# A change to a kernel

A Trainium2 kernel in Tile for eight cores. Each change is traced through the code before it is run; then its result is given, and at the end why.

## The kernel

This version passes the check below.

~~~python
import contextlib
import ml_dtypes
import numpy as np
from concourse import bass, mybir
F32 = mybir.dt.float32
BF = mybir.dt.bfloat16
ACT = mybir.ActivationFunctionType
ALU = mybir.AluOpType
AX = mybir.AxisListType
CORES = [list(range(8))]
CAP = 320.0
KV = 286
NT = 3
def input_shard_spec():
    return {}
def _consts():
    p = np.arange(128)
    ident = np.eye(128, dtype=np.float32)
    tri = (p[:, None] < p[None, :]).astype(np.float32)
    hm = np.stack([p // 8 == j for j in (0, 1, 2, 3, 8, 9, 10, 11)] + [(p // 8) % 8 == j for j in (4, 5, 6, 7)], 1).astype(np.float32)
    cb = np.concatenate([ident, tri, np.ones((128, 128), np.float32), hm], 1)
    inv = (1.0 / 10000.0 ** (np.arange(0, 8, 2, dtype=np.float32) / np.float32(8))).astype(np.float32)
    per = np.zeros((8, 128, 32), np.float32)
    d = np.arange(8)
    sign = np.where(d < 4, -1.0, 1.0).astype(np.float32)
    for r in range(8):
        for h in range(2):
            pos = (h * 1024 + r * 128 + p).astype(np.float32)
            fr = pos[:, None] * inv[d % 4][None, :]
            per[r, :, h * 8:h * 8 + 8] = np.cos(fr)
            per[r, :, 16 + h * 8:24 + h * 8] = np.sin(fr) * sign[None, :]
    low = (np.arange(8)[None, :] < np.arange(8)[:, None]).astype(np.float32)
    low = np.repeat(low[:, None, :, None], 128, 3)
    return cb, per, low
def kernel(tc, ins, outs):
    nc = tc.nc
    V, S, G, T = nc.vector, nc.scalar, nc.gpsimd, nc.tensor
    pid = nc.sync.partition_id()
    cb_np, per_np, low_np = _consts()
    cb_d = nc.inline_tensor(cb_np.astype(ml_dtypes.bfloat16), name="cb_const")
    per_d = nc.inline_tensor(per_np, name="per_const")
    low_d = nc.inline_tensor(low_np.astype(ml_dtypes.bfloat16), name="low_const")
    with contextlib.ExitStack() as es:
        cp = es.enter_context(tc.sbuf_pool(name="cp", bufs=1))
        wk = es.enter_context(tc.sbuf_pool(name="wk", bufs=2))
        ptp = es.enter_context(tc.sbuf_pool(name="ptp", bufs=6))
        qd = es.enter_context(tc.sbuf_pool(name="qd", bufs=3))
        sp = es.enter_context(tc.psum_pool(name="sp", bufs=2))
        op = es.enter_context(tc.psum_pool(name="op", bufs=1))
        gp = es.enter_context(tc.psum_pool(name="gp", bufs=2))
        yp = es.enter_context(tc.psum_pool(name="yp", bufs=1))
        def ct(shape, dt, name):
            return cp.tile(shape, dt, name=name, tag=name)
        def wt(shape, dt, name):
            return wk.tile(shape, dt, name=name, tag=name)
        ctag = ["g"]
        act_free = [True]
        evac2 = [True]
        def pt_(shape, dt, name):
            if ctag[0] == "g":
                return gp.tile(shape, dt, name=name, tag="g")
            return sps_(shape, dt, name) if ctag[0] == "sps" else oacc_(shape, dt, name)
        def oacc_(shape, dt, name):
            t = op.tile([128, 1024 if dt == BF else 512], dt, name=name, tag="oacc")
            return view(t, shape)
        def sps_(shape, dt, name):
            t = sp.tile([128, 2048 if dt == BF else 1024], dt, name=name, tag="sps")
            return view(t, shape)
        def view(t, shape):
            n = int(np.prod(shape[1:]))
            v = t[0:shape[0], 0:n]
            if len(shape) == 3:
                v = v.rearrange("p (a b) -> p a b", b=shape[2])
            elif len(shape) == 4:
                v = v.rearrange("p (a b c) -> p a b c", b=shape[2], c=shape[3])
            elif len(shape) == 5:
                v = v.rearrange("p (a b c d) -> p a b c d", b=shape[2], c=shape[3], d=shape[4])
            return v
        xin = ct([128, 2, 128], BF, "xin")
        nc.sync.dma_start(out=xin[:], in_=ins["L0_attn_x"].rearrange("b (h r p) d -> r p (b h) d", h=2, p=128)[bass.ds(pid, 1)].rearrange("r p h d -> (r p) h d"))
        cbt = ct([128, 396], BF, "cbt")
        S.dma_start(out=cbt[:], in_=cb_d[:, :])
        identb, tri, onesb, hmaskb = cbt[:, 0:128], cbt[:, 128:256], cbt[:, 256:384], cbt[:, 384:396]
        gw = ct([8, 128], BF, "gw")
        S.dma_start(out=gw[:], in_=ins["L0_ffn_gate_W"][:, :])
        ow = ct([128, 128], BF, "ow")
        S.dma_start(out=ow[:], in_=ins["L0_ffn_out_W"][:, :])
        ew = ct([128, 2, 128], BF, "ew")
        S.dma_start(out=ew[:], in_=ins["L0_ffn_expert_W"][0:2, :, :].rearrange("e h d -> h e d"))
        wqkv0 = ct([128, 3, 128], BF, "wqkv0")
        for i, n in enumerate(["Wq", "Wk", "Wv"]):
            nc.sync.dma_start(out=wqkv0[:, i, :], in_=ins["L0_attn_" + n][:, :])
        brow0 = ct([1, 3, 128], BF, "brow0")
        for i, n in enumerate(["bq", "bk", "bv"]):
            S.dma_start(out=brow0[:, i, :], in_=ins["L0_attn_" + n].rearrange("(o n) -> o n", o=1))
        qsc = ct([1, 1], BF, "qsc")
        nc.sync.dma_start(out=qsc[:], in_=ins["L0_attn_qk_scale"].rearrange("a b c d -> (a b c) d"))
        bo_row = ct([1, 2, 128], BF, "bo_row")
        nc.sync.dma_start(out=bo_row[:, 0, :], in_=ins["L0_attn_bo"].rearrange("(o n) -> o n", o=1))
        nc.sync.dma_start(out=bo_row[:, 1, :], in_=ins["L1_attn_bout"].rearrange("(o n) -> o n", o=1))
        per = ct([128, 32], F32, "per")
        nc.sync.dma_start(out=per[:], in_=per_d[bass.ds(pid, 1), :, :].rearrange("a p f -> (a p) f"))
        low = ct([1, 8, 128], BF, "low")
        nc.sync.dma_start(out=low[:], in_=low_d[bass.ds(pid, 1)].rearrange("a o r f -> (a o) r f"))
        wo0 = ct([128, 128], BF, "wo0")
        nc.sync.dma_start(out=wo0[:], in_=ins["L0_attn_Wo"][:, :])
        cen = ct([40, 128], BF, "cen")
        nc.sync.dma_start(out=cen[0:8, :], in_=ins["L1_ffn_group_centroids"][:, :])
        nc.sync.dma_start(out=cen[8:40, :], in_=ins["L1_ffn_expert_centroids"][:, :])
        eb_row = ct([1, 32], BF, "eb_row")
        nc.sync.dma_start(out=eb_row[:], in_=ins["L1_ffn_bias"].rearrange("(o n) -> o n", o=1))
        w1 = ct([128, 3, 128], BF, "w1")
        nc.sync.dma_start(out=w1[:], in_=ins["L1_attn_Wqkv"].rearrange("(s p) i -> p s i", p=128))
        brow1 = ct([1, 3, 128], BF, "brow1")
        nc.sync.dma_start(out=brow1[:], in_=ins["L1_attn_bqkv"].rearrange("(o s n) -> o s n", o=1, s=3))
        wo1 = ct([128, 128], BF, "wo1")
        nc.sync.dma_start(out=wo1[:], in_=ins["L1_attn_Wout"][:, :])
        sgw = ct([128, 256], BF, "sgw")
        suw = ct([128, 256], BF, "suw")
        sdw = ct([128, 2, 128], BF, "sdw")
        nc.sync.dma_start(out=sgw[:], in_=ins["L1_ffn_sg"][:, :])
        nc.sync.dma_start(out=suw[:], in_=ins["L1_ffn_su"][:, :])
        nc.sync.dma_start(out=sdw[:], in_=ins["L1_ffn_sd"].rearrange("(p c) d -> p c d", c=2))
        wgt = ct([128, 32, 256], BF, "wgt")
        wut = ct([128, 32, 256], BF, "wut")
        wdt = ct([128, 32, 2, 128], BF, "wdt")
        mhalf = ct([128, 1], F32, "mhalf")
        G.memset(mhalf[:], -0.5)
        onesf = ct([1, 128], F32, "onesf")
        G.memset(onesf[:], 1.0)
        xs = [ct([128, 128], F32, "x%d" % h) for h in range(2)]
        for h in range(2):
            V.tensor_copy(xs[h][:], xin[:, h, :])
        identf = ct([128, 128], F32, "identf")
        G.tensor_copy(identf[:], identb)
        kvs = [[ct([128, KV], BF, "kv%d%d" % (l, h)) for h in range(2)] for l in range(2)]
        for l in range(2):
            for h in range(2):
                G.memset(kvs[l][h][:, 128:KV], 1.0)
        gwT = ct([128, 8], F32, "gwT")
        Amat = ct([128, 2, 128], BF, "Amat")
        w1T = ct([128, 3, 128], BF, "w1T")
        wo1T = ct([128, 128], BF, "wo1T")
        cenT = ct([128, 40], F32, "cenT")
        ebb = ct([128, 32], F32, "ebb")
        biasb = [ct([128, 128], F32, "bias%d" % l) for l in range(2)]
        qsb = ct([128, 1], F32, "qsb")
        hmask = ct([128, 12], F32, "hmask")
        cntas = [[ct([1, 8, 32], BF, "cnta%d%d" % (l, h)) for h in range(2)] for l in range(2)]
        kvas = [[ct([128, 8, KV], BF, "kva%d%d" % (l, h)) for h in range(2)] for l in range(2)]
        qms = [[ct([128, 12, 128], BF, "qm%d" % h) for h in range(2)]] * 2
        def layernorm(x, need_f32, need_norm=False):
            st = wt([128, 6], F32, "st")
            mv = wt([128, 2], F32, "mv")
            V.bn_stats(st[:], x[:])
            V.bn_aggr(mv[:], st[:])
            rs = wt([128, 1], F32, "rs")
            ve = wt([128, 1], F32, "ve")
            V.tensor_scalar_add(ve[:], mv[:, 1:2], 1e-5)
            G.tensor_tensor(out=rs[:], in0=ve[:], in1=mhalf[:], op=ALU.pow)
            dt = F32 if need_f32 else BF
            xl = wt([128, 128], dt, "xl%d" % need_f32)
            V.tensor_scalar(out=xl[:], in0=x[:], scalar1=mv[:, 0:1], scalar2=rs[:], op0=ALU.subtract, op1=ALU.mult)
            ps = pt_([128, 128], dt, "lnps")
            T.transpose(ps[:], xl[:], identf[:] if need_f32 else identb)
            xtb = wt([128, 128], BF, "xtb%d" % need_f32)
            xtf = rn = None
            if need_f32:
                xtf = wt([128, 128], F32, "xtf")
                V.tensor_copy(xtf[:], ps[:])
                if evac2[0]:
                    S.copy(xtb[:], ps[:])
                else:
                    V.tensor_copy(xtb[:], ps[:])
            else:
                V.tensor_copy(xtb[:], ps[:])
            if need_norm:
                n2 = wt([128, 1], F32, "n2")
                V.tensor_tensor(out=n2[:], in0=rs[:], in1=rs[:], op=ALU.mult)
                V.scalar_tensor_tensor(out=n2[:], in0=mv[:, 1:2], scalar=128.0, in1=n2[:], op0=ALU.mult, op1=ALU.mult)
                rn = wt([128, 1], F32, "rn")
                G.tensor_tensor(out=rn[:], in0=n2[:], in1=mhalf[:], op=ALU.pow)
                V.tensor_scalar_min(rn[:], rn[:], 1e12)
            return xtb, xtf, rn
        def ffn0(h, by_tanh=False):
            x = xs[h]
            xtb, xtf, _ = layernorm(x, True)
            yield
            lg = pt_([128, 8], F32, "lg")
            T.matmul(lg[:], lhsT=xtf[:], rhs=gwT[:], start=True, stop=True)
            o = pt_([128, 2, 128], F32, "ffo")
            T.matmul(o[:], lhsT=xtb[:], rhs=Amat[:], start=True, stop=True)
            mx = wt([128, 1], F32, "mx")
            V.tensor_reduce(out=mx[:], in_=lg[:], axis=AX.X, op=ALU.max, negate=True)
            ex = wt([128, 8], F32, "ex")
            sm = wt([128, 1], F32, "sm")
            if by_tanh:
                V.tensor_scalar_mul(mx[:], mx[:], 0.5)
                S.activation(ex[:], lg[:], ACT.Tanh, bias=mx[:], scale=0.5)
                den = wt([128, 8], F32, "den")
                V.tensor_scalar(out=den[:], in0=ex[:], scalar1=-1.0, scalar2=1.0, op0=ALU.mult, op1=ALU.add)
                V.reciprocal(den[:], den[:])
                V.scalar_tensor_tensor(out=ex[:], in0=ex[:], scalar=1.0, in1=den[:], op0=ALU.add, op1=ALU.mult)
                yield
                V.tensor_reduce(out=sm[:], in_=ex[:], axis=AX.X, op=ALU.add)
            else:
                S.activation(ex[:], lg[:], ACT.Exp, bias=mx[:], accum_out=sm[:])
                yield
            thr = wt([128, 1], F32, "thr")
            V.tensor_scalar_mul(thr[:], sm[:], 0.3)
            V.reciprocal(sm[:], sm[:])
            gt = wt([128, 8], F32, "gt")
            cn = wt([128, 2], F32, "cn")
            V.tensor_scalar(out=gt[:], in0=ex[:], scalar1=thr[:], scalar2=0.0, op0=ALU.is_gt, op1=ALU.add, accum_out=cn[:, 1:2])
            V.tensor_scalar(out=cn[:, 0:1], in0=cn[:, 1:2], scalar1=-1.0, scalar2=8.0, op0=ALU.mult, op1=ALU.add)
            cs = wt([128, 2], F32, "cs")
            V.scalar_tensor_tensor(out=cs[:], in0=ex[:, 0:2], scalar=sm[:], in1=cn[:], op0=ALU.mult, op1=ALU.mult)
            for e in range(2):
                V.scalar_tensor_tensor(out=x[:], in0=o[:, e, :], scalar=cs[:, e:e + 1], in1=x[:], op0=ALU.mult, op1=ALU.add)
            yield
        def qkv(l, h):
            x = xs[h]
            xtb, _, _ = layernorm(x, False)
            yield
            pq = pt_([128, 3, 128], F32, "pq")
            T.matmul(pq[:], lhsT=xtb[:], rhs=(wqkv0 if l == 0 else w1T)[:], start=True, stop=False)
            T.matmul(pq[:], lhsT=onesb[0:1, :], rhs=(brow0 if l == 0 else brow1)[:], start=False, stop=True)
            kv = kvs[l][h]
            qn = wt([128, 2, 128], BF, "qn")
            qk3 = pq[:, 0:2, :].rearrange("p s (h d) -> p (s h) d", d=8)
            qn3 = qn[:].rearrange("p s (h d) -> p (s h) d", d=8)
            if l == 0:
                sq = wt([128, 256], F32, "sq")
                S.activation(sq[:], pq[:, 0:2, :].rearrange("p s d -> p (s d)"), ACT.Square)
                nr = wt([128, 32], F32, "nr")
                V.tensor_reduce(out=nr[:], in_=sq[:].rearrange("p (h d) -> p h d", d=8), axis=AX.X, op=ALU.add)
                S.activation(nr[:], nr[:], ACT.Sqrt)
                V.tensor_scalar_add(nr[:], nr[:], 1e-6)
                V.reciprocal(nr[:], nr[:])
                V.tensor_scalar_mul(nr[:, 0:16], nr[:, 0:16], qsb[:])
                V.tensor_tensor(out=qn3, in0=qk3, in1=nr[:].unsqueeze(2).to_broadcast([128, 32, 8]), op=ALU.mult)
            else:
                t1 = wt([128, 32, 8], F32, "t1")
                V.tensor_tensor(out=t1[:], in0=qk3, in1=per[:, h * 8:h * 8 + 8].unsqueeze(1).to_broadcast([128, 32, 8]), op=ALU.mult)
                t2 = wt([128, 32, 8], F32, "t2")
                for u in range(2):
                    V.tensor_tensor(out=t2[:, :, u * 4:u * 4 + 4], in0=qk3[:, :, (1 - u) * 4:(1 - u) * 4 + 4],
                                    in1=per[:, 16 + h * 8 + u * 4:16 + h * 8 + u * 4 + 4].unsqueeze(1).to_broadcast([128, 32, 4]), op=ALU.mult)
                V.tensor_tensor(out=qn3, in0=t1[:], in1=t2[:], op=ALU.add)
            S.copy(kv[:, 128:272].rearrange("p (k c) -> p k c", c=18)[:, :, 0:16], pq[:, 2, :].rearrange("p (k c) -> p k c", c=16))
            yield
            pT = pt_([128, 2, 128], BF, "qkT")
            T.transpose(pT[:, 1, :], qn[:, 1, :], identb)
            V.tensor_copy(kv[:, 0:128], pT[:, 1, :])
            T.transpose(pT[:, 0, :], qn[:, 0, :], identb)
            qT = wt([128, 128], BF, "qT")
            V.tensor_copy(qT[:], pT[:, 0, :])
            for j in range(12):
                V.tensor_scalar_mul(qms[l][h][:, j, :], qT[:], hmask[:, j:j + 1])
            yield
            kva = kvas[l][h]
            with tc.collective(replica_groups=CORES, shared_outs=[kva[:]], sems=1) as cc:
                (recv,) = cc.sems
                cc.remote_dma_broadcast_einops(kva[:], kv[:], remote_sem=recv, repeat="R p f -> S p R f")
                cc.wait_inc(recv, 16, acquire=[kva[:]])
            if l == 1:
                V.tensor_tensor(out=x[:], in0=x[:], in1=biasb[l][:], op=ALU.add)
            yield
        oaccs = {}
        lastpt = []
        def attn(l, qh, kh, wide):
            scale = 1.0 if l == 0 else float(1.0 / np.sqrt(np.float32(8)))
            if kh == 0:
                oaccs[l, qh] = oacc_([128, 512], F32, "oacc%d%d" % (l, qh))
            oacc = oaccs[l, qh]
            pts = {}
            def av(r):
                for jp, i in ([(jp, i) for jp in range(2) for i in (1, 3, 0, 2)] if wide else
                              [(jp, 2 * i2 + i) for i2 in range(2) for jp in range(2) for i in range(2)]):
                        T.matmul(
                            oacc[32 * i:32 * i + 32, jp * 256:(jp + 1) * 256],
                            lhsT=kvas[l][kh][:, r, 128 + 18 * (2 * i + jp):160 + 18 * (2 * i + jp)],
                            rhs=pts[r, i % 2][:, i // 2, jp * 256:(jp + 1) * 256],
                            start=(kh == 0 and r == 0 and jp == 0), stop=(kh == 1 and r == 7),
                            skip_group_check=True,
                        )
            for r in range(8):
                for ip in range(2):
                    st = sps_([128, 2, 512], F32, "st")
                    for a in range(2):
                        T.matmul(
                            st[:, a, :],
                            lhsT=kvas[l][kh][64 * a * ip:64 * a * ip + (64 if ip else 128), r, 0:128],
                            rhs=qms[l][qh][64 * a * ip:64 * a * ip + (64 if ip else 128), 8 if ip else 4 * a:12 if ip else 4 * a + 4, :],
                            start=True, stop=True,
                        )
                    pt = ptp.tile([128, 2, 512], BF, name="pt", tag="pt")
                    S.activation(pt[:], st[:], ACT.Exp, scale=scale)
                    pts[r, ip] = pt
                    lastpt[:] = [pt]
                    if ip == 1 and r > 0:
                        av(r - 1)
                    yield
            av(7)
        def post(l, h):
            x = xs[h]
            osb = wt([128, 2, 2, 128], F32, "osb")
            of = osb[:].rearrange("p a b c -> p (a b c)")
            n = 256 if act_free[0] else 512
            V.tensor_copy(of[:, 0:n], oaccs[l, h][:, 0:n])
            if n < 512:
                S.copy(of[:, n:512], oaccs[l, h][:, n:512])
            yield
            ot = (pt_ if ctag[0] == "g" else sps_)([128, 2, 2, 4, 32], F32, "ot")
            for jp in range(2):
                for hf in range(2):
                    T.transpose(ot[:, jp, hf, :, :], osb[:, jp, hf, :], identf[:])
            rc = wt([128, 2, 2, 4], F32, "rc")
            V.reciprocal(rc[:], ot[:, :, :, :, 16])
            at = wt([128, 128], BF, "at")
            av = at[:].rearrange("p (i j f d) -> p f j i d", i=4, j=2, f=2, d=8)
            for hf in range(2):
                V.tensor_tensor(
                    out=av[:, hf], in0=ot[:, :, hf, :, hf * 8:hf * 8 + 8],
                    in1=rc[:, :, hf, :].unsqueeze(3).to_broadcast([128, 2, 4, 8]), op=ALU.mult)
            yield
            pT = pt_([128, 128], BF, "atT_")
            T.transpose(pT[:], at[:], identb)
            atT = wt([128, 128], BF, "atT")
            V.tensor_copy(atT[:], pT[:])
            po = pt_([128, 128], F32, "po")
            T.matmul(po[:], lhsT=atT[:], rhs=(wo0 if l == 0 else wo1T)[:], start=True, stop=True)
            V.tensor_tensor(out=x[:], in0=po[:], in1=x[:], op=ALU.add)
            yield
        routed = {}
        def router(l, h):
            x = xs[h]
            xtb, xtf, rn = layernorm(x, True, True)
            yield
            raw = pt_([128, 40], F32, "raw")
            T.matmul(raw[:], lhsT=xtf[:], rhs=cenT[:], start=True, stop=True)
            g8 = wt([128, 8], F32, "g8")
            V.max(out=g8[:], in_=raw[:, 0:8])
            ms = wt([128, 32], F32, "ms")
            V.scalar_tensor_tensor(out=ms[:], in0=raw[:, 8:40], scalar=rn[:], in1=ebb[:], op0=ALU.mult, op1=ALU.add)
            pen = wt([128, 8], F32, "pen")
            V.tensor_scalar(out=pen[:], in0=raw[:, 0:8], scalar1=g8[:, 3:4], scalar2=-1.0, op0=ALU.is_ge, op1=ALU.add)
            msv = ms[:].rearrange("p (g k) -> p g k", k=4)
            V.scalar_tensor_tensor(out=msv, in0=pen[:].unsqueeze(2).to_broadcast([128, 8, 4]), scalar=1e9, in1=msv, op0=ALU.mult, op1=ALU.add)
            yield
            e8 = wt([128, 8], F32, "e8")
            V.max(out=e8[:], in_=ms[:])
            M = wt([128, 32], BF, "M")
            V.tensor_scalar(out=M[:], in0=ms[:], scalar1=e8[:, 3:4], scalar2=None, op0=ALU.is_ge)
            pc = pt_([1, 32], F32, "pc")
            T.matmul(pc[:], lhsT=onesb[:, 0:1], rhs=M[:], start=True, stop=True)
            cnt = wt([1, 32], BF, "cnt")
            V.tensor_copy(cnt[:], pc[:])
            cnta = cntas[l][h]
            with tc.collective(replica_groups=CORES, shared_outs=[cnta[:]], sems=1) as cc:
                (recv,) = cc.sems
                cc.remote_dma_broadcast_einops(cnta[:], cnt[:], remote_sem=recv, repeat="R p f -> S p R f")
                cc.wait_inc(recv, 16, acquire=[cnta[:]])
            routed[l, h] = (xtb, None)
            yield
            nm = wt([128, 1], F32, "nm")
            V.tensor_scalar_mul(nm[:], e8[:, 0:1], -0.5)
            tt = wt([128, 32], F32, "tt")
            S.activation(tt[:], ms[:], ACT.Tanh, bias=nm[:], scale=0.5)
            td = wt([128, 32], F32, "td")
            V.tensor_scalar(out=td[:], in0=tt[:], scalar1=-1.0, scalar2=1.0, op0=ALU.mult, op1=ALU.add)
            V.reciprocal(td[:], td[:])
            gx = wt([128, 32], F32, "gx")
            V.scalar_tensor_tensor(out=gx[:], in0=tt[:], scalar=1.0, in1=td[:], op0=ALU.add, op1=ALU.mult)
            sm = wt([128, 1], F32, "gsm")
            V.tensor_tensor(out=gx[:], in0=gx[:], in1=M[:], op=ALU.mult)
            V.tensor_reduce(out=sm[:], in_=gx[:], axis=AX.X, op=ALU.add)
            V.reciprocal(sm[:], sm[:])
            V.tensor_scalar_mul(gx[:], gx[:], sm[:])
            yield
            pos = pt_([128, 32], F32, "pos")
            T.matmul(pos[:], lhsT=tri, rhs=M[:], start=True, stop=False)
            if h == 1:
                for r in range(8):
                    T.matmul(pos[:], lhsT=onesb[0:1, :], rhs=cntas[l][0][:, r, :], start=False, stop=False)
            for r in range(8):
                T.matmul(pos[:], lhsT=low[:, r, :], rhs=cnta[:, r, :], start=False, stop=(r == 7))
            gk = wt([128, 32], F32, "gk")
            V.scalar_tensor_tensor(out=gk[:], in0=pos[:], scalar=CAP, in1=gx[:], op0=ALU.is_lt, op1=ALU.mult)
            pg = pt_([32, 128], F32, "pg")
            T.transpose(pg[:], gk[:], identf[:])
            gT = wt([32, 128], BF, "gT")
            V.tensor_copy(gT[:], pg[:])
            routed[l, h] = (xtb, gT)
            yield
        def wg_(e):
            return (sgw[:, :] if e < 0 else wgt[:, e, :]).rearrange("d (p c) -> d c p", c=2)
        def wu_(e):
            return (suw[:, :] if e < 0 else wut[:, e, :]).rearrange("d (p c) -> d c p", c=2)
        def wd_(e):
            return sdw if e < 0 else wdt[:, e]
        moes = {}
        def experts(l, h, ntanh, by_act=False):
            x = xs[h]
            xtb = routed[l, h][0]
            yT = yp.tile([128, 128], F32, name="yT", tag="yT")
            xg = wt([128, 32, 128], BF, "xg")
            order = list(range(-1, 32))
            done_xg = [0]
            pend = []
            cnt = [0]
            def need(e, big):
                n = 8 if big and not by_act else 4
                while done_xg[0] <= e:
                    e0 = done_xg[0]
                    n = min(n, 32 - e0)
                    pb = sps_([128, n, 128], F32, "pb") if n == 8 else gp.tile([128, 4, 128], F32, name="pb", tag="g")
                    for k in range(n):
                        T.matmul(pb[:, k, :], lhsT=identb[0:32, e0 + k:e0 + k + 1].to_broadcast([32, 128]), rhs=routed[l, h][1][:], start=True, stop=True)
                    src = pb
                    if big:
                        src = wt([128, 8, 128], BF, "gbs")
                        S.copy(src[:, 0:n], pb[:])
                    V.tensor_tensor(out=xg[:, e0:e0 + n, :], in0=src[:, 0:n], in1=xtb[:].unsqueeze(1).to_broadcast([128, n, 128]), op=ALU.mult)
                    done_xg[0] += n
            def flush(keep):
                while len(pend) > keep:
                    e, hs = pend.pop(0)
                    for c in range(2):
                        T.matmul(yT[:], lhsT=hs[:, c, :], rhs=wd_(e)[:, c, :], start=(cnt[0] == 0), stop=(cnt[0] == 65))
                        cnt[0] += 1
            def upart(es, a_, half):
                for e in es:
                    need(e, not half)
                u = gp.tile([128, 2, 2, 128], F32, name="u", tag="g")
                for k, e in enumerate(es):
                    for c in range(2):
                        T.matmul(u[:, k, c, :], lhsT=wu_(e)[:, c, :], rhs=xtb[:] if e < 0 else xg[:, e, :], start=True, stop=True)
                hs = ptp.tile([128, 2, 2, 128], BF, name="hs", tag="hs")
                n = len(es)
                if half:
                    V.scalar_tensor_tensor(out=hs[:, 0:n], in0=a_, scalar=0.5, in1=u[:, 0:n], op0=ALU.mult, op1=ALU.mult)
                else:
                    V.tensor_tensor(out=hs[:, 0:n], in0=a_, in1=u[:, 0:n], op=ALU.mult)
                for k, e in enumerate(es):
                    pend.append((e, hs[:, k]))
            for p in range(ntanh):
                es = order[2 * p:2 * p + 2]
                g = gp.tile([128, 2, 2, 128], F32, name="g", tag="g")
                for k, e in enumerate(es):
                    for c in range(2):
                        T.matmul(g[:, k, c, :], lhsT=wg_(e)[:, c, :], rhs=xtb[:], start=True, stop=True)
                th = ptp.tile([128, 2, 2, 128], BF, name="th", tag="th")
                S.activation(th[:], g[:], ACT.Tanh, scale=0.5)
                a_ = ptp.tile([128, 2, 2, 128], BF, name="a_", tag="a_")
                V.scalar_tensor_tensor(out=a_[:], in0=th[:], scalar=1.0, in1=g[:], op0=ALU.add, op1=ALU.mult)
                upart(es, a_[:], True)
                flush(2)
                yield
            moes[l, h] = True
            rest = order[2 * ntanh:]
            quads = [rest[0:1]] + [rest[i:i + 4] for i in range(1, len(rest), 4)]
            sgs = {}
            zb = []
            def hold():
                if not zb:
                    z = wt([128, 1], F32, "zb")
                    V.tensor_scalar(out=z[:], in0=lastpt[0][:, 0, 0:1], scalar1=0.0, scalar2=0.0, op0=ALU.is_lt, op1=ALU.mult)
                    zb.append(z)
                return zb[0][:]
            def gpart(q):
                es = quads[q]
                n = len(es)
                g = sps_([128, 4, 2, 128], F32, "gq")
                for k, e in enumerate(es):
                    for c in range(2):
                        T.matmul(g[:, k, c, :], lhsT=wg_(e)[:, c, :], rhs=xtb[:], start=True, stop=True)
                sg = ptp.tile([128, 4, 2, 128], BF, name="sg", tag="sg")
                S.activation(sg[:, 0:n], g[:, 0:n], ACT.Silu, bias=hold())
                sgs[q] = sg
            LA = 2 if by_act else 3
            for q in range(min(LA, len(quads))):
                gpart(q)
                yield
            while routed[l, h][1] is None:
                yield
            def uquad(q):
                es = quads[q]
                n = len(es)
                for e in es:
                    need(e, True)
                u = sps_([128, 4, 2, 128], F32, "uq")
                for k, e in enumerate(es):
                    for c in range(2):
                        T.matmul(u[:, k, c, :], lhsT=wu_(e)[:, c, :], rhs=xtb[:] if e < 0 else xg[:, e, :], start=True, stop=True)
                us = qd.tile([128, 4, 2, 128], BF, name="us", tag="us")
                S.copy(us[:, 0:n], u[:, 0:n])
                hs = qd.tile([128, 4, 2, 128], BF, name="hq", tag="hq")
                V.tensor_tensor(out=hs[:, 0:n], in0=sgs[q][:, 0:n], in1=us[:, 0:n], op=ALU.mult)
                for k, e in enumerate(es):
                    pend.append((e, hs[:, k]))
            for q in range(len(quads)):
                if by_act:
                    uquad(q)
                    flush(4)
                    yield
                for k in range(0, 0 if by_act else len(quads[q]), 2):
                    es = quads[q][k:k + 2]
                    upart(es, sgs[q][:, k:k + len(es)], False)
                    flush(2)
                    yield
                if q + LA < len(quads):
                    gpart(q + LA)
            flush(0)
            V.scalar_tensor_tensor(out=x[:], in0=yT[:], scalar=0.5, in1=x[:], op0=ALU.mult, op1=ALU.add)
            yield
        def out_half(h):
            ob = wt([128, 128], BF, "ob")
            V.tensor_copy(ob[:], xs[h][:])
            oall = ct([128, 8, 128], BF, "oall%d" % h)
            with tc.collective(replica_groups=CORES, shared_outs=[oall[:]], sems=1) as cc:
                (recv,) = cc.sems
                cc.remote_dma_broadcast_einops(oall[:], ob[:], remote_sem=recv, repeat="R p f -> S p R f")
                cc.wait_inc(recv, 16, acquire=[oall[:]])
            nc.sync.dma_start(
                out=outs[0][0, h * 1024:(h + 1) * 1024, :].rearrange("(r p) d -> p r d", p=128), in_=oall[:])
            yield
        def prep0():
            pw = pt_([128, 128], BF, "pw")
            T.transpose(pw[:], ow[:], identb)
            owT = wt([128, 128], BF, "owT")
            V.tensor_copy(owT[:], pw[:])
            pw = pt_([128, 8], BF, "pwg")
            T.transpose(pw[:], gw[:], identb[0:8, 0:8])
            V.tensor_copy(gwT[:], pw[:])
            pA = pt_([128, 2, 128], F32, "pA")
            for e in range(2):
                T.matmul(pA[:, e, :], lhsT=ew[:, e, :], rhs=owT[:], start=True, stop=True)
            S.mul(Amat[:], pA[:], 0.5)
        def prep_qs():
            V.tensor_copy(hmask[:], hmaskb)
            qsf = wt([1, 1], F32, "qsf")
            V.tensor_copy(qsf[:], qsc[:])
            pqs = pt_([128, 1], F32, "pqs")
            T.matmul(pqs[:], lhsT=onesf[0:1, :], rhs=qsf[:], start=True, stop=True)
            V.tensor_copy(qsb[:], pqs[:])
        def bias_prep(l):
            pbb = pt_([128, 128], F32, "pbb")
            T.matmul(pbb[:], lhsT=onesb[0:1, :], rhs=bo_row[:, l, :], start=True, stop=True)
            V.tensor_copy(biasb[l][:], pbb[:])
        def prep1():
            z = wt([128, 1], F32, "z1")
            V.tensor_scalar(out=z[:], in0=lastpt[0][:, 0, 0:1], scalar1=0.0, scalar2=0.0, op0=ALU.is_lt, op1=ALU.mult)
            identz = wt([128, 128], BF, "identz")
            V.tensor_scalar_add(identz[:], identb, z[:])
            cf_ = wt([40, 128], F32, "cenf")
            V.tensor_scalar_add(cf_[:], cen[:], z[0:40, :])
            cs_ = wt([40, 128], F32, "cens")
            V.tensor_tensor(out=cs_[:], in0=cf_[:], in1=cf_[:], op=ALU.mult)
            cn_ = wt([40, 1], F32, "cenn")
            V.tensor_reduce(out=cn_[:], in_=cs_[:], axis=AX.X, op=ALU.add)
            G.tensor_tensor(out=cn_[:], in0=cn_[:], in1=mhalf[0:40, 0:1], op=ALU.pow)
            V.tensor_scalar_min(cn_[:], cn_[:], 1e12)
            V.tensor_scalar_mul(cf_[:], cf_[:], cn_[:])
            yield
            pw1 = pt_([128, 3, 128], BF, "pw1")
            for i in range(3):
                T.transpose(pw1[:, i, :], w1[:, i, :], identz[:])
            V.tensor_copy(w1T[:], pw1[:])
            yield
            pw = pt_([128, 128], BF, "pw2")
            T.transpose(pw[:], wo1[:], identz[:])
            V.tensor_copy(wo1T[:], pw[:])
            yield
            bias_prep(1)
            yield
            bias_prep(0)
            for h in range(2):
                V.tensor_tensor(out=xs[h][:], in0=xs[h][:], in1=biasb[0][:], op=ALU.add)
            yield
            peb = pt_([128, 32], F32, "peb")
            T.matmul(peb[:], lhsT=onesb[0:1, :], rhs=eb_row[:], start=True, stop=True)
            V.tensor_copy(ebb[:], peb[:])
            yield
            yield
            pcn = pt_([128, 40], F32, "pcn")
            T.transpose(pcn[:], cf_[:], identf[0:40, 0:40])
            V.tensor_copy(cenT[:], pcn[:])
            yield
        def run(*gens):
            live = list(gens)
            while live:
                for g in list(live):
                    try:
                        next(g)
                    except StopIteration:
                        live.remove(g)
        def chain(*gens):
            for g in gens:
                yield from g
        def merge(main, side, ratio, lead=0):
            acc = 0.0
            for _ in range(lead):
                next(side, None)
            for _ in main:
                acc += ratio
                while acc >= 1.0:
                    acc -= 1.0
                    next(side, None)
            for _ in side:
                pass
        def until(gen, cond):
            for _ in gen:
                if cond():
                    return
                yield
        def tagged(gen, tag):
            while True:
                ctag[0] = tag
                try:
                    next(gen)
                except StopIteration:
                    ctag[0] = "g"
                    return
                ctag[0] = "g"
                yield
        def load_experts():
            for w in (wgt, wut, wdt):
                V.tensor_copy(w[0:1, :, 0:1].rearrange("p (a b) c -> p a (b c)", a=4)[:, :, 0:1] if w is not wdt else w[0:1, :, 0, 0:1].rearrange("p (a b) c -> p a (b c)", a=4)[:, :, 0:1],
                              kvas[0][1][0:1, 0:4, 0:1])
            for q in range(4):
                e = slice(q * 8, q * 8 + 8)
                nc.sync.dma_start(out=wgt[:, e, :], in_=ins["L1_ffn_wg"][e].rearrange("e d h -> d e h"))
                nc.sync.dma_start(out=wut[:, e, :], in_=ins["L1_ffn_wu"][e].rearrange("e d h -> d e h"))
                nc.sync.dma_start(out=wdt[:, e, :, :], in_=ins["L1_ffn_wd"][e].rearrange("e (p c) d -> p e c d", c=2))
            yield
        prep0()
        run(ffn0(0), tagged(ffn0(1), "sps"))
        pre = wt([128, 1], F32, "pre")
        S.activation(pre[:], xs[1][:, 0:1], ACT.Square)
        S.activation(pre[:], pre[:], ACT.Sqrt)
        prep_qs()
        run(qkv(0, 0), tagged(qkv(0, 1), "sps"))
        act_free[0] = False
        evac2[0] = False
        merge(chain(attn(0, 0, 0, True), attn(0, 0, 1, True)), chain(iter([None] * 6), prep1(), load_experts()), 0.5)
        mA = []
        def sideA(l, pre, nt):
            yield from pre
            yield from router(l, 0)
            m = experts(l, 0, nt, True)
            mA.append(m)
            yield from until(m, lambda: (l, 0) in moes)
        merge(chain(attn(0, 1, 0, True), attn(0, 1, 1, True)), sideA(0, chain(post(0, 0), ffn0(0)), NT), 0.8)
        act_free[0] = True
        run(tagged(chain(post(0, 1), ffn0(1, True), router(0, 1)), "oacc"), mA.pop())
        run(tagged(qkv(1, 0), "oacc"), experts(0, 1, 0))
        act_free[0] = False
        merge(attn(1, 0, 0, True), qkv(1, 1), 0.5)
        for _ in attn(1, 0, 1, True):
            pass
        merge(chain(attn(1, 1, 0, True), attn(1, 1, 1, True)), sideA(1, post(1, 0), NT), 0.8)
        act_free[0] = True
        run(tagged(chain(post(1, 1), router(1, 1)), "oacc"), chain(mA.pop(), out_half(0)))
        for _ in chain(experts(1, 1, 0), out_half(1)):
            pass
~~~

## The check

Each version is built for the chip and then run in the instruction-level simulator with its race detector on. The run must end, and the outputs must be finite and agree with the reference within bounds. A version can fail by a data race, a semaphore race, a deadlock, NaN or inf, wrong values, a read of memory that it has not written, or a refusal by the build. The simulator fills memory that was never written with NaN and refuses most reads of bytes that still belong to an earlier tile. Tile gives a tile its slot at its first write; tiles of one tag take their slots in the order in which the code first writes them, while other ready work may be reordered; a deadlock over slots is found when the kernel is built.

## Change 1, to the kernel above

~~~diff
--- before.py
+++ after.py
@@ -9,6 +9,7 @@
 AX = mybir.AxisListType
 CORES = [list(range(8))]
 CAP = 320.0
+SAFE = 60.0
 KV = 286
 NT = 3
 def input_shard_spec():
@@ -129,8 +130,6 @@
         onesf = ct([1, 128], F32, "onesf")
         G.memset(onesf[:], 1.0)
         xs = [ct([128, 128], F32, "x%d" % h) for h in range(2)]
-        for h in range(2):
-            V.tensor_copy(xs[h][:], xin[:, h, :])
         identf = ct([128, 128], F32, "identf")
         G.tensor_copy(identf[:], identb)
         kvs = [[ct([128, KV], BF, "kv%d%d" % (l, h)) for h in range(2)] for l in range(2)]
@@ -146,7 +145,7 @@
         biasb = [ct([128, 128], F32, "bias%d" % l) for l in range(2)]
         qsb = ct([128, 1], F32, "qsb")
         hmask = ct([128, 12], F32, "hmask")
-        cntas = [[ct([1, 8, 32], BF, "cnta%d%d" % (l, h)) for h in range(2)] for l in range(2)]
+        cntas = [[ct([1, 8, 33], BF, "cnta%d%d" % (l, h)) for h in range(2)] for l in range(2)]
         kvas = [[ct([128, 8, KV], BF, "kva%d%d" % (l, h)) for h in range(2)] for l in range(2)]
         qms = [[ct([128, 12, 128], BF, "qm%d" % h) for h in range(2)]] * 2
         def layernorm(x, need_f32, need_norm=False):
@@ -265,7 +264,44 @@
                 cc.wait_inc(recv, 16, acquire=[kva[:]])
             if l == 1:
                 V.tensor_tensor(out=x[:], in0=x[:], in1=biasb[l][:], op=ALU.add)
-            yield
+                yield
+                q2 = wt([128, 256], F32, "q2")
+                qf = qn[:].rearrange("p s d -> p (s d)")
+                V.tensor_tensor(out=q2[:], in0=qf, in1=qf, op=ALU.mult)
+                n8 = wt([128, 32], F32, "n8")
+                V.tensor_reduce(out=n8[:], in_=q2[:].rearrange("p (h d) -> p h d", d=8), axis=AX.X, op=ALU.add)
+                nx = wt([128, 1], F32, "nx")
+                V.tensor_reduce(out=nx[:], in_=n8[:], axis=AX.X, op=ALU.max)
+                V.tensor_scalar(out=nx[:], in0=nx[:], scalar1=float(SAFE * np.sqrt(8.0)), scalar2=None, op0=ALU.is_le)
+                V.tensor_tensor(out=nx[:], in0=nx[:], in1=safe0[:], op=ALU.mult)
+                V.tensor_scalar(out=risk[h][:], in0=nx[:], scalar1=-1.0, scalar2=1.0, op0=ALU.mult, op1=ALU.add)
+            yield
+        def row_max(l, qh):
+            mm = wt([128, 16, 2], F32, "mm")
+            for hd in range(16):
+                hb, ip = hd // 8, (hd // 4) % 2
+                rows = slice(64 * hb * ip, 64 * hb * ip + (64 if ip else 128))
+                lq = qms[l][qh][rows, (8 if ip else 4 * hb) + hd % 4, :]
+                for kh in range(2):
+                    ps = sps_([128, 8, 128], F32, "smax")
+                    for a in range(2):
+                        T.matmul(ps[:, 4 * a:4 * a + 4, :], lhsT=lq, rhs=kvas[l][kh][rows, 4 * a:4 * a + 4, 0:128], start=True, stop=True)
+                    V.tensor_reduce(out=mm[:, hd, kh:kh + 1], in_=ps[:].rearrange("p a b -> p (a b)"), axis=AX.X, op=ALU.max)
+            nmx = wt([128, 16], F32, "nmx")
+            V.tensor_reduce(out=nmx[:], in_=mm[:], axis=AX.X, op=ALU.max, negate=True)
+            hi = wt([128, 16], BF, "nhi")
+            V.tensor_copy(hi[:], nmx[:])
+            V.tensor_tensor(out=nmx[:], in0=nmx[:], in1=hi[:], op=ALU.subtract)
+            dg = wt([128, 512], BF, "dg")
+            V.memset(dg[:], 0.0)
+            V.tensor_copy(dg[:, 0:496:33], hi[:])
+            V.tensor_copy(dg[:, 16:512:33], nmx[:])
+            rows = wt([32, 16, 128], BF, "mrows")
+            for hd in range(16):
+                pm = pt_([32, 128], BF, "pm")
+                T.transpose(pm[:], dg[:, hd * 32:hd * 32 + 32], identb)
+                V.tensor_copy(rows[:, hd, :], pm[:])
+            return rows
         oaccs = {}
         lastpt = []
         def attn(l, qh, kh, wide):
@@ -274,6 +310,7 @@
                 oaccs[l, qh] = oacc_([128, 512], F32, "oacc%d%d" % (l, qh))
             oacc = oaccs[l, qh]
             pts = {}
+            mrows = row_max(l, qh) if guard[0] else None
             def av(r):
                 for jp, i in ([(jp, i) for jp in range(2) for i in (1, 3, 0, 2)] if wide else
                               [(jp, 2 * i2 + i) for i2 in range(2) for jp in range(2) for i in range(2)]):
@@ -292,8 +329,10 @@
                             st[:, a, :],
                             lhsT=kvas[l][kh][64 * a * ip:64 * a * ip + (64 if ip else 128), r, 0:128],
                             rhs=qms[l][qh][64 * a * ip:64 * a * ip + (64 if ip else 128), 8 if ip else 4 * a:12 if ip else 4 * a + 4, :],
-                            start=True, stop=True,
+                            start=True, stop=not guard[0],
                         )
+                        if guard[0]:
+                            T.matmul(st[:, a, :], lhsT=onesb[0:32, :], rhs=mrows[:, 8 * a + 4 * ip:8 * a + 4 * ip + 4, :], start=False, stop=True)
                     pt = ptp.tile([128, 2, 512], BF, name="pt", tag="pt")
                     S.activation(pt[:], st[:], ACT.Exp, scale=scale)
                     pts[r, ip] = pt
@@ -333,6 +372,9 @@
             V.tensor_tensor(out=x[:], in0=po[:], in1=x[:], op=ALU.add)
             yield
         routed = {}
+        guard = [False]
+        risk = [ct([128, 1], F32, "risk%d" % h) for h in range(2)]
+        safe0 = ct([128, 1], F32, "safe0")
         def router(l, h):
             x = xs[h]
             xtb, xtf, rn = layernorm(x, True, True)
@@ -350,11 +392,12 @@
             yield
             e8 = wt([128, 8], F32, "e8")
             V.max(out=e8[:], in_=ms[:])
-            M = wt([128, 32], BF, "M")
-            V.tensor_scalar(out=M[:], in0=ms[:], scalar1=e8[:, 3:4], scalar2=None, op0=ALU.is_ge)
-            pc = pt_([1, 32], F32, "pc")
+            M = wt([128, 33], BF, "M")
+            V.tensor_copy(M[:, 32:33], risk[h][:])
+            V.tensor_scalar(out=M[:, 0:32], in0=ms[:], scalar1=e8[:, 3:4], scalar2=None, op0=ALU.is_ge)
+            pc = pt_([1, 33], F32, "pc")
             T.matmul(pc[:], lhsT=onesb[:, 0:1], rhs=M[:], start=True, stop=True)
-            cnt = wt([1, 32], BF, "cnt")
+            cnt = wt([1, 33], BF, "cnt")
             V.tensor_copy(cnt[:], pc[:])
             cnta = cntas[l][h]
             with tc.collective(replica_groups=CORES, shared_outs=[cnta[:]], sems=1) as cc:
@@ -373,18 +416,18 @@
             gx = wt([128, 32], F32, "gx")
             V.scalar_tensor_tensor(out=gx[:], in0=tt[:], scalar=1.0, in1=td[:], op0=ALU.add, op1=ALU.mult)
             sm = wt([128, 1], F32, "gsm")
-            V.tensor_tensor(out=gx[:], in0=gx[:], in1=M[:], op=ALU.mult)
+            V.tensor_tensor(out=gx[:], in0=gx[:], in1=M[:, 0:32], op=ALU.mult)
             V.tensor_reduce(out=sm[:], in_=gx[:], axis=AX.X, op=ALU.add)
             V.reciprocal(sm[:], sm[:])
             V.tensor_scalar_mul(gx[:], gx[:], sm[:])
             yield
             pos = pt_([128, 32], F32, "pos")
-            T.matmul(pos[:], lhsT=tri, rhs=M[:], start=True, stop=False)
+            T.matmul(pos[:], lhsT=tri, rhs=M[:, 0:32], start=True, stop=False)
             if h == 1:
                 for r in range(8):
-                    T.matmul(pos[:], lhsT=onesb[0:1, :], rhs=cntas[l][0][:, r, :], start=False, stop=False)
+                    T.matmul(pos[:], lhsT=onesb[0:1, :], rhs=cntas[l][0][:, r, 0:32], start=False, stop=False)
             for r in range(8):
-                T.matmul(pos[:], lhsT=low[:, r, :], rhs=cnta[:, r, :], start=False, stop=(r == 7))
+                T.matmul(pos[:], lhsT=low[:, r, :], rhs=cnta[:, r, 0:32], start=False, stop=(r == 7))
             gk = wt([128, 32], F32, "gk")
             V.scalar_tensor_tensor(out=gk[:], in0=pos[:], scalar=CAP, in1=gx[:], op0=ALU.is_lt, op1=ALU.mult)
             pg = pt_([32, 128], F32, "pg")
@@ -514,10 +557,11 @@
             flush(0)
             V.scalar_tensor_tensor(out=x[:], in0=yT[:], scalar=0.5, in1=x[:], op0=ALU.mult, op1=ALU.add)
             yield
+        oalls = [ct([128, 8, 128], BF, "oall%d" % h) for h in range(2)]
         def out_half(h):
             ob = wt([128, 128], BF, "ob")
             V.tensor_copy(ob[:], xs[h][:])
-            oall = ct([128, 8, 128], BF, "oall%d" % h)
+            oall = oalls[h]
             with tc.collective(replica_groups=CORES, shared_outs=[oall[:]], sems=1) as cc:
                 (recv,) = cc.sems
                 cc.remote_dma_broadcast_einops(oall[:], ob[:], remote_sem=recv, repeat="R p f -> S p R f")
@@ -544,10 +588,18 @@
             pqs = pt_([128, 1], F32, "pqs")
             T.matmul(pqs[:], lhsT=onesf[0:1, :], rhs=qsf[:], start=True, stop=True)
             V.tensor_copy(qsb[:], pqs[:])
+            lo_ = wt([128, 1], F32, "qslo")
+            V.tensor_scalar(out=safe0[:], in0=qsb[:], scalar1=SAFE, scalar2=None, op0=ALU.is_le)
+            V.tensor_scalar(out=lo_[:], in0=qsb[:], scalar1=-SAFE, scalar2=None, op0=ALU.is_ge)
+            V.tensor_tensor(out=safe0[:], in0=safe0[:], in1=lo_[:], op=ALU.mult)
         def bias_prep(l):
             pbb = pt_([128, 128], F32, "pbb")
             T.matmul(pbb[:], lhsT=onesb[0:1, :], rhs=bo_row[:, l, :], start=True, stop=True)
             V.tensor_copy(biasb[l][:], pbb[:])
+        def bias_add():
+            for h in range(2):
+                V.tensor_tensor(out=xs[h][:], in0=xs[h][:], in1=biasb[0][:], op=ALU.add)
+            yield
         def prep1():
             z = wt([128, 1], F32, "z1")
             V.tensor_scalar(out=z[:], in0=lastpt[0][:, 0, 0:1], scalar1=0.0, scalar2=0.0, op0=ALU.is_lt, op1=ALU.mult)
@@ -575,9 +627,7 @@
             bias_prep(1)
             yield
             bias_prep(0)
-            for h in range(2):
-                V.tensor_tensor(out=xs[h][:], in0=xs[h][:], in1=biasb[0][:], op=ALU.add)
-            yield
+            yield from bias_add()
             peb = pt_([128, 32], F32, "peb")
             T.matmul(peb[:], lhsT=onesb[0:1, :], rhs=eb_row[:], start=True, stop=True)
             V.tensor_copy(ebb[:], peb[:])
@@ -634,33 +684,53 @@
                 nc.sync.dma_start(out=wut[:, e, :], in_=ins["L1_ffn_wu"][e].rearrange("e d h -> d e h"))
                 nc.sync.dma_start(out=wdt[:, e, :, :], in_=ins["L1_ffn_wd"][e].rearrange("e (p c) d -> p e c d", c=2))
             yield
+        def program():
+            for st in (oaccs, routed, moes):
+                st.clear()
+            act_free[0] = evac2[0] = True
+            ctag[0] = "g"
+            for h in range(2):
+                V.tensor_copy(xs[h][:], xin[:, h, :])
+            run(ffn0(0), tagged(ffn0(1), "sps"))
+            pre = wt([128, 1], F32, "pre")
+            S.activation(pre[:], xs[1][:, 0:1], ACT.Square)
+            S.activation(pre[:], pre[:], ACT.Sqrt)
+            if not guard[0]:
+                prep_qs()
+            run(qkv(0, 0), tagged(qkv(0, 1), "sps"))
+            act_free[0] = False
+            evac2[0] = False
+            merge(chain(attn(0, 0, 0, True), attn(0, 0, 1, True)), chain(iter([None] * 6), *([bias_add()] if guard[0] else [prep1(), load_experts()])), 0.5)
+            mA = []
+            def sideA(l, pre, nt):
+                yield from pre
+                yield from router(l, 0)
+                m = experts(l, 0, nt, True)
+                mA.append(m)
+                yield from until(m, lambda: (l, 0) in moes)
+            merge(chain(attn(0, 1, 0, True), attn(0, 1, 1, True)), sideA(0, chain(post(0, 0), ffn0(0)), NT), 0.8)
+            act_free[0] = True
+            run(tagged(chain(post(0, 1), ffn0(1, True), router(0, 1)), "oacc"), mA.pop())
+            run(tagged(qkv(1, 0), "oacc"), experts(0, 1, 0))
+            act_free[0] = False
+            merge(attn(1, 0, 0, True), qkv(1, 1), 0.5)
+            for _ in attn(1, 0, 1, True):
+                pass
+            merge(chain(attn(1, 1, 0, True), attn(1, 1, 1, True)), sideA(1, post(1, 0), NT), 0.8)
+            act_free[0] = True
+            run(tagged(chain(post(1, 1), router(1, 1)), "oacc"), chain(mA.pop(), out_half(0)))
+            for _ in chain(experts(1, 1, 0), out_half(1)):
+                pass
         prep0()
-        run(ffn0(0), tagged(ffn0(1), "sps"))
-        pre = wt([128, 1], F32, "pre")
-        S.activation(pre[:], xs[1][:, 0:1], ACT.Square)
-        S.activation(pre[:], pre[:], ACT.Sqrt)
-        prep_qs()
-        run(qkv(0, 0), tagged(qkv(0, 1), "sps"))
-        act_free[0] = False
-        evac2[0] = False
-        merge(chain(attn(0, 0, 0, True), attn(0, 0, 1, True)), chain(iter([None] * 6), prep1(), load_experts()), 0.5)
-        mA = []
-        def sideA(l, pre, nt):
-            yield from pre
-            yield from router(l, 0)
-            m = experts(l, 0, nt, True)
-            mA.append(m)
-            yield from until(m, lambda: (l, 0) in moes)
-        merge(chain(attn(0, 1, 0, True), attn(0, 1, 1, True)), sideA(0, chain(post(0, 0), ffn0(0)), NT), 0.8)
-        act_free[0] = True
-        run(tagged(chain(post(0, 1), ffn0(1, True), router(0, 1)), "oacc"), mA.pop())
-        run(tagged(qkv(1, 0), "oacc"), experts(0, 1, 0))
-        act_free[0] = False
-        merge(attn(1, 0, 0, True), qkv(1, 1), 0.5)
-        for _ in attn(1, 0, 1, True):
-            pass
-        merge(chain(attn(1, 1, 0, True), attn(1, 1, 1, True)), sideA(1, post(1, 0), NT), 0.8)
-        act_free[0] = True
-        run(tagged(chain(post(1, 1), router(1, 1)), "oacc"), chain(mA.pop(), out_half(0)))
-        for _ in chain(experts(1, 1, 0), out_half(1)):
-            pass
+        program()
+        fl = wt([1, 2, 8], F32, "fl")
+        for h in range(2):
+            V.tensor_copy(fl[:, h, :], cntas[1][h][:, :, 32])
+        fs = wt([1, 1], F32, "fs")
+        V.tensor_reduce(out=fs[:], in_=fl[:].rearrange("p a b -> p (a b)"), axis=AX.X, op=ALU.add)
+        fi = wt([1, 1], mybir.dt.int32, "fi")
+        V.tensor_copy(fi[:], fs[:])
+        rv = nc.values_load(fi[0:1, 0:1], min_val=0, max_val=2048)
+        with tc.If(rv > 0):
+            guard[0] = True
+            program()
~~~

### Trace

**Step 1. The diff, hunk by hunk.**
- `SAFE = 60.0` is a new constant.
- The two `V.tensor_copy(xs[h][:], xin[:, h, :])` move from setup into `program()`.
- `cntas` grows from `[1, 8, 32]` to `[1, 8, 33]`.
- `qkv`: the `l == 1` branch gains a yield, tiles `q2`, `n8`, `nx`, a read of `safe0` and a write of `risk[h]`.
- New `row_max`: tag `sps`, `pt_` tiles `pm`, tiles `mm`, `nmx`, `nhi`, `dg`, `mrows`.
- `attn` calls it when `guard[0]` holds, and adds a second matmul per `st` half.
- `guard`, `risk` (two `[128, 1]` tiles) and `safe0` are created before `router`.
- `router`: `M`, `pc`, `cnt` widen to 33 columns, and column 32 comes from `risk[h]`.
- `oalls` is created once. `prep_qs` writes `safe0`. `bias_add` is split out.
- The driver becomes `program()`, run once, then again under `tc.If(rv > 0)` with `rv` loaded from `cntas[1]`.

**Step 2. Space, in bytes per partition.** Four parts make up the total.
- `cp`: the three expert weights are 49152, `kvas` 18304, `qms` 6144, `oalls` 4096. With the small tiles padded to 32 bytes the pool comes to about 97824.
- `wk`: old tags are about 22272 per buffer (`xg` 8192, `gbs` 2048, `osb` 2048, `sq`, `t1`, `t2` 1024 each, the rest small). New ones are `mrows` 4096, `dg` 1024, `q2` 1024 and about 544 of small tiles, which makes 28960. Two buffers take 57920.
- `ptp`: (2048 + 1024 + 1024 + 1024 + 2048) × 6 = 43008.
- `qd`: 4096 × 3 = 12288.

The total is 211040. The Trainium skill's SBUF page gives about 208 KiB usable, which is 212992. The sum fits by roughly 1.9 KiB, a thin margin but no refusal on these numbers.

**Step 3. Widened count tile.** Does every reader of `M` and `cnta` still see 32 columns where it needs them? `gx` uses `M[:, 0:32]`, `pos` uses `M[:, 0:32]`, `cntas[l][0][:, r, 0:32]` and `cnta[:, r, 0:32]`. The broadcast sends `cnt[:]` of `[1, 33]` into `[1, 8, 33]`. `pc` is `[1, 33]` fp32, inside one bank. Shapes agree.

**Step 4. Column 32: who writes `risk[h]` before the first read?** The read is `V.tensor_copy(M[:, 32:33], risk[h][:])`, with no condition on `l`. The only write in the code is `V.tensor_scalar(out=risk[h][:], in0=nx[:], ...)` in `qkv`. Its indentation puts it inside `if l == 1:`, beside the add of `biasb[l]`.

Run the program order for the first call of `program()`:
1. `ffn0(0)` and `ffn0(1)`: no mention of `risk`.
2. `prep_qs()`: writes `safe0` from `qsb`, nothing to `risk`.
3. `qkv(0, 0)` and `qkv(0, 1)`: `l == 0`, so the branch is skipped and neither tile is written.
4. `attn(0, 0, 0)` and `attn(0, 0, 1)` with `prep1()` and `load_experts()`: no mention.
5. `sideA(0, ...)` runs `router(0, 0)`, which copies `risk[0][:]` into `M[:, 32:33]`.
6. `router(0, 1)` copies `risk[1][:]`.
7. Only afterwards does `qkv(1, 0)` write `risk[0]`, and `qkv(1, 1)` writes `risk[1]`.

`risk = [ct([128, 1], F32, "risk%d" % h) for h in range(2)]` creates the tiles without a memset, and no other line fills them. So the copy in step 5 reads 128 × 4 bytes that nothing has written. It is traced earlier than the write, so dependency tracking cannot place the write before it; at most the later write waits for the read.

**Step 5. What follows from that read.** If the read were let through, the fill would be NaN. `M[:, 32]` would be NaN, the matmul into `pc` would give NaN in column 32, and `cnt` and `cntas[0][0]` would carry it over all cores. The layer-0 readers take `0:32` only, so the outputs would not be touched; the NaN would be on the way only. The unwritten read comes earlier than that NaN.

**Step 6. `safe0`.** Is it written before its read in `qkv(1, h)`? `prep_qs()` runs in the first `program()` when `guard[0]` is false, and `V.tensor_tensor(out=safe0[:], in0=safe0[:], in1=lo_[:], op=ALU.mult)` follows the `is_le` write. It closes there; the second run reuses the bytes.

**Step 7. `xs`.** Does the moved copy come before every use? `prep0()` does not read `xs`, and the copies open `program()` ahead of `ffn0`. Closed by the `xin` copy.

**Step 8. `row_max` indexing.** For hd = 0: all 128 rows, `qms` column 0. For hd = 6: hb 0, ip 1, rows 0:64, column 10. For hd = 15: rows 64:128, column 11. These agree with the heads of `st[:, a, :]` at `8 * a + 4 * ip`. The diagonal `0:496:33` gives 0, 33, ..., 495, sixteen places, and `16:512:33` ends at 511. Each `ps` half is 512 fp32 columns, one bank. Layout holds.

**Step 9. Guarded layer 1.** Which keys does `attn(1, 0, 0)` use for its maximum? `row_max` reads `kvas[1][1]`, while `merge(attn(1, 0, 0, True), qkv(1, 1), 0.5)` traces the new broadcast later. So the maximum comes in part from the first run's keys, and `attn(1, 0, 1)` recomputes another one, although both add into the same `oacc`. The offsets can differ. This is a real weakness, but it needs `rv > 0` at run time, and the inputs' sizes are not printed.

**Step 10. The conditional.** `rv` sums `cntas[1]` over all cores, equal everywhere, at most 2048, so the cores agree on the branch. Whether the builder takes collectives inside `tc.If` is not shown by the printed lines.

**Step 11. Weighing.** The unwritten `risk[0]` in `router(0, 0)` is met on every schedule and every input, well before the conditional. The stale maximum is met only with the guard on, and the space total fits narrowly. The forecast is a failure by a read of memory never written, at the copy of `risk[h]` into `M[:, 32:33]` in layer 0.

Verdict before the run: it reads memory that it has not written, or goes out of bounds (chance of passing: 4 in 100).

### Result

The version read memory that it had not written, or went out of bounds.

~~~text
concourse.bass_interp.WorkerFailure: Worker process crashed during simulation: 1 (exit code 1), 2 (exit code 1), 3 (exit code 1), 4 (exit code 1), 5 (exit code 1), 6 (exit code 1), 7 (exit code 1), 8 (exit code 1)
Worker 1 raised RuntimeError: Attempt to read data for sbuf tensor risk0_205 (id: 58) accessed memory that's uninitialized
(The other workers' errors are in this exception's `raised`, and on stderr.)
~~~

## Trying a fix

Step 4 found this: worker 1's sbuf tensor `risk0_205` (id 58) is `risk[0]`, read by `router(0, 0)` before `qkv(1, 0)` writes it; all eight workers crash. Both `risk` tiles need a defined zero before `program()`, which also keeps column 32 of `M` written.

~~~diff
--- before.py
+++ after.py
@@ -375,4 +375,6 @@
         guard = [False]
         risk = [ct([128, 1], F32, "risk%d" % h) for h in range(2)]
+        for h in range(2):
+            V.memset(risk[h][:], 0.0)
         safe0 = ct([128, 1], F32, "safe0")
         def router(l, h):
~~~

Both memsets precede every router, so layer 0 sends zeros and layer 1 overwrites them with the real flags before its routers read. No tile is added, so the total of 211040 bytes stays. The end of the kernel now runs: `values_load`, and, if `rv > 0`, collectives under `tc.If` and the stale layer-1 maximum of step 9. The build already accepted the conditional, so a pass is likelier than not. Chance of passing: 77 in 100.

The patched version passed the check.

The pass confirms that the two memsets end the unwritten read, with no part of the change given up. It does not show that the guarded arm ran, and nothing ran on a chip. "need a defined zero" asks too much: another small finite value serves too, since layer 0's column 32 is ignored. "layer 0 sends zeros" fails in a guarded rerun, which sends the first run's flags. Step 9's stale maximum remains to mend.

## Why change 1 failed

The rule is the checker's: a `V.tensor_copy` that reads never-written SBUF bytes is refused, whether or not the value is used later. Before the change `M` had 32 columns, all written from `ms`, and no `risk` tile existed.

By the code, a chip's output would not depend on the garbage: the readers of `cntas[0]` take `0:32`, and the flag reads only `cntas[1]`, after `qkv(1, h)` has written both tiles.

The trace in hindsight. The forecast before the run was right, and step 4 decided it. Step 5 correctly confines the garbage to column 32 of layer 0.

Step 10 left open whether the builder takes collectives under `tc.If`. The failing version reached simulation, which settles that doubt for the build, and likewise step 2's doubt about space.

To carry over. When a tile carried between layers is written only in one layer's branch but read by a function that both layers call, walk the driver from the first call and check that a write comes before the first read, even where the value is later ignored.
